# A change to a kernel

A Trainium2 kernel in raw Bass. Each change is traced through the code before it is run; then its result is given, and at the end why.

## The inputs

The reference program's inputs, by name, type and shape:

~~~text
x: float32 [2, 512, 128]
ctx_768: float32 [2, 154, 96]
L0_xattn_Wq: float32 [128, 128]
L0_xattn_bq: float32 [128]
L0_xattn_Wk: float32 [96, 128]
L0_xattn_bk: float32 [128]
L0_xattn_Wv: float32 [96, 128]
L0_xattn_bv: float32 [128]
L0_xattn_Wo: float32 [128, 128]
L0_xattn_bo: float32 [128]
L0_ffn_w_gate: int32 [384, 128]
L0_ffn_w_up: int32 [384, 128]
L0_ffn_w_down: int32 [128, 384]
L1_xattn_W_d2v: float32 [128, 96]
L1_xattn_b_d2v: float32 [128]
L1_xattn_W_img: float32 [128, 128]
L1_xattn_b_img: float32 [128]
L1_xattn_W_txt: float32 [128, 128]
L1_xattn_b_txt: float32 [128]
L1_xattn_W_att0: float32 [64, 128]
L1_xattn_b_att0: float32 [64]
L1_xattn_W_att1: float32 [64, 128]
L1_xattn_b_att1: float32 [64]
L1_xattn_W_f1: float32 [512, 256]
L1_xattn_b_f1: float32 [512]
L1_xattn_W_f2: float32 [128, 512]
L1_xattn_b_f2: float32 [128]
L1_ffn_sim_matrix: float32 [128, 16]
L1_ffn_gates: float32 [16]
L1_ffn_q_proj: float32 [16, 128, 128]
L1_ffn_k_proj: float32 [16, 128, 128]
L1_ffn_v_proj: float32 [16, 128, 128]
L1_ffn_o_proj: float32 [16, 128, 128]
~~~

## The kernel

This version passes the check below. Parts that the changes do not touch are left out, as marked.

~~~python
from contextlib import ExitStack
import concourse.bass as bass
from concourse import mybir
F32 = mybir.dt.float32
BF16 = mybir.dt.bfloat16
F32R = mybir.dt.float32r
I32 = mybir.dt.int32
ALU = mybir.AluOpType
ACT = mybir.ActivationFunctionType
AX = mybir.AxisListType
EPS_LN = 1e-5
CLAMP = 10000.0
MAGIC = 12582912.0
NEG = -1.0e30
R = 128
def build(nc, x, ctx_kv, Wq, bq, Wk, bk, Wv, bv, Wo, bo, w_gate, w_up, w_down,
          W_d2v, b_d2v, W_img, b_img, W_txt, b_txt, W_att0, b_att0, W_att1, b_att1,
          W_f1, b_f1, W_f2, b_f2, sim_matrix, gates, q_proj, k_proj, v_proj, o_proj, out):
    B, T, C = x.shape
    NK, CK = ctx_kv.shape[1:]
    NT = B * T // R
    TB = T // R
    H = 16
    D = C // H
    HG = 4
    NG = H // HG
    NX = 3
    NS = 4
    KM = R
    KT = NK - KM
    KP = 32
    KW = KM + KP
    HC = w_gate.shape[0] // R
    FC = W_f1.shape[0] // R
    E = sim_matrix.shape[1]
    HA = W_att0.shape[0]
    NC = B * NK
    SC0 = float(D) ** -0.5
    SC1 = float(C) ** -0.5
    with ExitStack() as stack:
        def sb(name, shape, dt=F32):
            return stack.enter_context(nc.sbuf_tensor(name, shape, dt))
# ... lines 43 to 48 stand in the diff
                sems[name] = stack.enter_context(nc.semaphore(name))
            return sems[name]
        def low_ready(m):
            if m < 2 * E:
# ... lines 53 to 55 left out
            return S("xlo"), 2 * E + (m - 2 * E) // 2 + 1
        PS = stack.enter_context(nc.psum_tensor("PS", [R, 8, 512], F32))
        def bank(k, n=512, off=0, rows=R):
            return PS[0:rows, k, off:off + n]
# ... lines 60 to 66 stand in the diff
        X = sb("X", [R, NT, C])
        XN = sb("XN", [R, NT, C])
        XNT = sb("XNT", [R, NT * R])
        XB = sb("XB", [R, NT, C])
# ... lines 71 to 74 left out
        SEL = sb("SEL", [96, E, R], BF16)
        WE = sb("WE", [R, E, 3, C])
        OE = sb("OE", [R, E, C])
        SIM = sb("SIM", [R, E])
        SIM2 = sb("SIM2", [R, E])
        simr = sb("simr", [R, E])
# ... lines 81 to 96 left out
        ctxT = eb("ctxT", [CK, B, NK])
        ctxTail = eb("ctxTail", [CK, B, HG, KP])
        Wq_s = eb("Wq_s", [R, C])
        Wk_s = eb("Wk_s", [CK, C])
        Wv_s = eb("Wv_s", [CK, C])
        Wo_s = eb("Wo_s", [R, C])
# ... lines 103 to 120 stand in the diff
        SG = eb("SG", [R, 2, T])
        HH = eb("HH", [R, HC, T])
        WL = [eb("WL0", [R, CK]), eb("WL1", [R, C]), eb("WL2", [R, C]), eb("WL3", [R, C]), eb("WL4", [R, C]),
              eb("WL5", [R, FC * 2 * C]), eb("WL6", [R, FC * R])]
        WQb = [eb(f"WQb{j}", list(WL[j].shape), BF16) for j in range(7)]
        WLt = eb("WLt", [R, FC * 2 * C], BF16)
        WQT = [eb("WQT0", [CK, R], BF16), eb("WQT1", [R, R], BF16), eb("WQT2", [R, R], BF16), eb("WQT3", [R, R], BF16),
               eb("WQT4", [R, R], BF16), eb("WQT5", [R, FC * 2, R], BF16), eb("WQT6", [R, FC, R], BF16)]
        wsum = eb("wsum", [R, 7])
        wsc = eb("wsc", [R, 7])
        wth = eb("wth", [R, 2, 7])
        amax = eb("amax", [R, 6])
# ... lines 133 to 140 left out
        IMG = eb("IMG", [R, NC])
        QI = eb("QI", [R, NC], BF16)
        KA = [eb(f"KA{l}", [R, B, NK]) for l in range(2)]
        KKm = [eb(f"KKm{l}", [R, B, R]) for l in range(2)]
        KKt = [eb(f"KKt{l}", [KT, B, R]) for l in range(2)]
        avg = eb("avg", [R, B])
        avga = eb("avga", [R, 2])
# ... lines 148 to 164 stand in the diff
        WEl = sb("WEl", [R, E, 3, C], F32R)
        OEh = sb("OEh", [R, E, C], F32R)
        OEl = sb("OEl", [R, E, C], F32R)
        XE = sb("XE", [R, NX, T])
        XEh = sb("XEh", [R, NX, T], F32R)
        XEl = sb("XEl", [R, NX, T], F32R)
        RWS = sb("RWS", [R, NT, 96], BF16)
# ... lines 172 to 175 left out
        AOT = sb("AOT", [R, NT * R])
# ... lines 177 to 187 left out
        def _(sp):
            for b in range(B):
                sp.dma_start(X[:, b * TB:(b + 1) * TB, :], x[b].rearrange("(i p) c -> p i c", p=R)).then_inc(S("ld_x"), 16)
            sp.dma_start(CM[:, :, :], ctx_kv[:, 0:KM, :].rearrange("b p c -> p b c")).then_inc(S("ld_ctx"), 16)
            sp.dma_start(CT[:, :, :], ctx_kv[:, KM:NK, :].rearrange("b p c -> p b c")).then_inc(S("ld_ctx"), 16)
# ... lines 193 to 195 left out
            for k, v in enumerate((bq, bk)):
                sp.dma_start(cols[:, k:k + 1], v.rearrange("(p o) -> p o", o=1)).then_inc(S("ld_attn"), 16)
            sp.dma_start(rows_b[:, 0, :], bv.rearrange("(o c) -> o c", o=1).to_broadcast([R, C])).then_inc(S("ld_attn"), 16)
            sp.dma_start(Wo_s[:, :], Wo).then_inc(S("ld_wo"), 16)
            sp.dma_start(rows_b[:, 1, :], bo.rearrange("(o c) -> o c", o=1).to_broadcast([R, C])).then_inc(S("ld_wo"), 16)
# ... lines 201 to 207 left out
                sp.dma_start(OE[:, s:s + 4, :], o_proj[s:s + 4].rearrange("e c h -> c e h")).then_inc(S("ld_oe"), 16)
            for b in range(B):
                sp.wait_ge(S("out_ready"), b + 1)
                sp.dma_start(out[b].rearrange("(i p) c -> p i c", p=R), X[:, b * TB:(b + 1) * TB, :]).then_inc(S("st_out"), 16)
# ... lines 212 to 270 stand in the diff
            ln_rstd(4)
            for b in range(B):
                sl = slice(b * TB, (b + 1) * TB)
                rsqrt(rn[:, sl], ssq[:, sl], vare[:, sl], 1e-12, S("ssq"), S("rn"), TB * (b + 1), R)
            def low_part(m):
# ... lines 276 to 278 left out
                pool.tensor_tensor(XEl[:, m % NX, :], XE[:, m % NX, :], XEh[:, m % NX, :].bitcast(F32), ALU.subtract).then_inc(S("xlo_gpsimd"), 1)
            for e in range(E):
                pool.wait_ge(S("w_hi"), e + 1)
                pool.tensor_tensor(WEl[:, e, :, :], WE[:, e, :, :], WEh[:, e, :, :].bitcast(F32), ALU.subtract).then_inc(S("w_lo"), 1)
            for e in range(0, E, 4):
                pool.wait_ge(S("o_hi"), e // 4 + 1)
                pool.tensor_tensor(OEl[:, e:e + 4, :], OE[:, e:e + 4, :], OEh[:, e:e + 4, :].bitcast(F32), ALU.subtract).then_inc(S("o_lo"), 1)
# ... lines 286 to 288 left out
        def _(act):
            for j, w in enumerate((W_d2v, W_img, W_txt, W_att0, W_att1)):
                act.dma_start(WL[j][0:w.shape[0], :], w).then_inc(S("ld_wl"), 16)
            act.dma_start(WL[5][:, :].rearrange("p (k c) -> p k c", k=FC), W_f1.rearrange("(k p) c -> p k c", p=R)).then_inc(S("ld_wl"), 16)
            act.dma_start(WL[6][:, :], W_f2).then_inc(S("ld_wl"), 16)
            for k, v in enumerate((b_d2v, b_img, b_txt)):
                act.dma_start(cols[:, 2 + k:3 + k], v.rearrange("(p o) -> p o", o=1)).then_inc(S("ld_bl"), 16)
            for k, v in enumerate((b_att0, b_att1)):
                for d in range(2):
                    act.dma_start(cols[d * HA:(d + 1) * HA, 5 + k:6 + k], v.rearrange("(p o) -> p o", o=1)).then_inc(S("ld_bl"), 16)
            with nc.allow_non_contiguous_dma(reason="a bias of 512 values, one per partition and chunk"):
                act.dma_start(bfc[:, :], b_f1.rearrange("(k p) -> p k", p=R)).then_inc(S("ld_bl"), 16)
# ... lines 301 to 306 stand in the diff
                if n < NT * NG:
                    act.wait_ge(S("shifted"), n + 1)
                    if n >= 2:
                        act.wait_ge(S("probs_turned"), n - 1)
# ... lines 311 to 316 stand in the diff
                    if m >= 2:
                        act.wait_ge(S("pv"), m - 1)
                    act.activation(PT0[:, m % 2, :], PS[:, 4:6, :].rearrange("p a b -> p (a b)")[:, 0:(HG + 1) * R],
                                   ACT.Copy).then_inc(S("probsT"), 1)
# ... lines 321 to 325 left out
            for l in range(2):
# ... lines 327 to 329 left out
                for i in range(NT):
                    act.activation(P1[:, i, :], PS[:, i // 2, (i % 2) * NK:(i % 2 + 1) * NK], ACT.Exp, bias=nm1[:, i:i + 1],
                                   scale=SC1, accum_out=den1[:, i:i + 1]).then_inc(S("p1"), 1)
                act.wait_ge(S("p1_turned"), 2 * (l + 1))
                for b in range(B):
                    act.activation(PX1[:, b * T:(b + 1) * T], bank(6 + b, rows=KT), ACT.Copy).then_inc(S("p1_tail"), 1)
            act.wait_ge(S("f1b"), 1)
            for n in range(B * FC):
                b, k = divmod(n, FC)
                act.wait_ge(S("h_sum"), n + 1)
                act.activation(HT[:, k, b * T:(b + 1) * T], bank(n % 4), ACT.Relu, bias=f1b[:, k, b:b + 1],
                               scale=osc[:, 5:6]).then_inc(S("h"), 1)
            act.wait_ge(S("sc"), 6)
            for k in range(FC):
                act.activation(HT[:, k, :], HT[:, k, :], ACT.Copy, scale=rinv[:, 5:6], bias=MAGIC).then_inc(S("h_rnd"), 1)
# ... lines 345 to 351 left out
            def high_part(m):
# ... lines 353 to 355 left out
                act.activation(XEh[:, m % NX, :], XE[:, m % NX, :], ACT.Copy).then_inc(S("xhi"), 1)
            def weight_high(e):
                act.activation(WEh[:, e, :, :], WE[:, e, :, :], ACT.Copy).then_inc(S("w_hi"), 1)
            def causal_scalar(b, t):
                k0 = 3 * b
                if 1 <= t < TB + 1:
# ... lines 362 to 366 left out
                    act.activation(PCT[:, n % 2, 0:(q + 1) * R], bank(k0 + 1, (q + 1) * R), ACT.Copy).then_inc(S("pcT"), 1)
                if t < TB:
# ... lines 369 to 372 left out
                    act.activation(PC[:, n % 2, 0:(t + 1) * R], bank(k0, (t + 1) * R), ACT.Exp, bias=cnm[:, n:n + 1],
                                   scale=SC1, accum_out=cden[:, n:n + 1]).then_inc(S("pc"), 1)
                if t == 0:
                    act.wait_ge(S("v_turned"), b + 1)
                    act.activation(VV[:, b * TB:(b + 1) * TB, :].rearrange("p i c -> p (i c)"), bank(k0 + 2), ACT.Copy).then_inc(S("vv"), 1)
# ... lines 378 to 383 left out
            for m in range(4 * E):
# ... lines 385 to 389 left out
                if ph == 1 and e % 4 == 0:
                    act.activation(OEh[:, e:e + 4, :], OE[:, e:e + 4, :], ACT.Copy).then_inc(S("o_hi"), 1)
                if ph in (1, 2) and e == 0:
                    b = ph - 1
                    act.wait_ge(S("expert"), m)
                    act.activation(qkT[:, 0, b * T:(b + 1) * T], bank(3 * b), ACT.Copy).then_inc(S("qkv_out"), 1)
                    if b:
                        act.wait_ge(S("v_turned"), b)
                    act.activation(VC[:, :], bank(3 * b + 2), ACT.Copy).then_inc(S("qkv_out"), 1)
                if ph in (1, 2) and 1 <= e <= TB + 4:
                    causal_scalar(ph - 1, e - 1)
                if ph == 3 and e == 0:
                    act.wait_ge(S("expert"), m)
                    act.activation(OC[:, :], bank(0), ACT.Copy).then_inc(S("oc"), 1)
            act.wait_ge(S("expert"), 4 * E)
            act.wait_ge(S("oc_turned"), 1)
            act.activation(OC[:, :], bank(1), ACT.Copy).then_inc(S("oc"), 1)
        @block.tensor
        def _(pe):
            def turn(dst, src, n=R, idn=ident):
                return pe.transpose(dst, src, idn[0:n, 0:n])
            def ln_turn(stage, banks):
                for b in range(B):
                    for i in range(TB):
                        t = b * TB + i
# ... lines 415 to 421 stand in the diff
                last = turn(bank(0, KT, b * NK + KM, CK), CT[:, b, :], KT)
            last.then_inc(S("ctxT_ps"), 1)
            ln_turn(1, [1, 2])
            pe.wait_ge(S("ld_attn"), 16 * 6)
            pe.wait_ge(S("ctxT"), 3)
            pe.matmul(bank(3, NC), Wk_s[:, :], ctxT[:, :, :].rearrange("p b k -> p (b k)"), start=True, stop=True).then_inc(S("k_ps"), 1)
            for b in range(B):
                pe.matmul(bank(4, C, b * C), ctxT[:, b, 0:KM], Wv_s[:, :], start=True, stop=True)
                last = pe.matmul(bank(5, C, b * C), ctxTail[:, b, :, :].rearrange("p j k -> p (j k)"), Wv_s[:, :], start=True, stop=True)
            last.then_inc(S("v_ps"), 1)
# ... lines 432 to 453 stand in the diff
                if n >= 1:
                    pe.wait_ge(S("probsT"), n)
                for j in range(HG):
                    turn(bank(4, R, j * R), P0[:, n % 2, j * KM:(j + 1) * KM])
                turn(bank(5, R), P0[:, n % 2, HG * KM:]).then_inc(S("probs_turned"), 1)
            def pv(n):
                i, g = divmod(n, NG)
# ... lines 461 to 465 left out
                pe.matmul(bank(6, HG * w, g * HG * w), PT0[:, n % 2, HG * R:], VT[:, b, g, :, :].rearrange("p j d -> p (j d)"),
                          start=True, stop=False, skip_group_check=True)
                for j in range(HG):
                    last = pe.matmul(bank(6, w, (g * HG + j) * w), PT0[:, n % 2, j * R:(j + 1) * R], VM[:, b, g * HG + j, :],
                                     start=False, stop=j == HG - 1, skip_group_check=True)
                last.then_inc(S("pv"), 1)
            def turn_heads(i):
# ... lines 473 to 478 stand in the diff
                pe.matmul(bank(7, C, R), OT[:, :], Wo_s[:, :], start=True, stop=True).then_inc(S("attn"), 1)
# ... lines 480 to 485 stand in the diff
                    pv(n - 4)
                if n >= 9 and (n - 9) % NG == 0 and (n - 9) // NG < NT:
                    turn_heads((n - 9) // NG)
                if n >= 11 and (n - 11) % NG == 0:
                    project((n - 11) // NG)
# ... lines 491 to 506 left out
            def column_turn(k):
                pe.wait_ge(S("amax"), k + 1)
                pe.transpose(bank(6, R, 0, 1), amax[:, k:k + 1], ident[:, :]).then_inc(S("mxT"), 1)
            def spread(k):
                pe.wait_ge(S("mxr"), k + 1)
                pe.matmul(bank(6, 1), ones[0:1, :], grow[0:1, k:k + 1], start=True, stop=True).then_inc(S("mxb"), 1)
# ... lines 513 to 515 left out
            def context_step(t):
# ... lines 517 to 520 left out
                if t == 2:
                    pe.wait_ge(S("qx0"), 1)
                    pe.matmul(bank(7, NC), WQT[0][:, :], QC[:, :], start=True, stop=True).then_inc(S("bn0"), 1)
                if t == 5:
                    pe.wait_ge(S("qx1"), 1)
                    pe.matmul(bank(7, NC), WQT[1][:, :], QV[:, :], start=True, stop=True).then_inc(S("bn1"), 1)
                if t == 8:
                    pe.wait_ge(S("qx2"), 1)
                    for l in range(2):
                        pe.matmul(bank(7 - l, NC), WQT[3 + l][:, :], QI[:, :], start=True, stop=True).then_inc(S("bn_kv"), 1)
                if t == 9:
                    pe.wait_ge(S("ka"), 2)
                    for l in range(2):
                        for b in range(B):
                            turn(bank(6, R, (2 * l + b) * R), KA[l][:, b, 0:KM])
# ... lines 536 to 542 stand in the diff
                    if t == 0:
                        if b:
                            pe.wait_ge(S("ln2_XT"), b)
                        for i in range(TB):
# ... lines 547 to 570 left out
            for b in range(B):
# ... lines 572 to 574 left out
                pe.matmul(bank(b), WQT[2][:, :], QX[:, b * T:(b + 1) * T], start=True, stop=True).then_inc(S("bn_txt"), 1)
            for l in range(2):
# ... lines 577 to 587 left out
                for b in range(B):
# ... lines 589 to 591 left out
                    pe.matmul(bank(b), KKt[l][:, b, :], PX1[:, b * T:(b + 1) * T], start=False, stop=True).then_inc(S("upd"), 1)
# ... lines 593 to 597 left out
            for n in range(B * FC):
# ... lines 599 to 602 left out
                pe.matmul(bank(n % 4), WQT[5][:, 2 * k, :], QX[:, b * T:(b + 1) * T], start=True, stop=True).then_inc(S("h_sum"), 1)
            spread_max(5)
            pe.wait_ge(S("qh"), FC)
# ... lines 606 to 616 left out
            def weights_row(m):
# ... lines 618 to 620 left out
                pe.matmul(bank(6 + m % 2), SEL[:, e, :], RWT[:, b * T:(b + 1) * T], start=True, stop=True).then_inc(S("wrow"), 1)
# ... lines 622 to 679 left out
                        last = turn(bank(k0 + 1, R, i * R), AO[:, b * TB + i, :])
                    last.then_inc(S("aoT_ps"), 1)
            pe.wait_ge(S("rw_parts"), 1)
            for i in range(NT):
# ... lines 684 to 690 stand in the diff
                ph, e = divmod(m, E)
                if m + 3 < 4 * E:
                    weights_row(m + 3)
                expert(m)
# ... lines 695 to 700 left out
        def _(v):
            chain = [0]
            def link(ins):
                chain[0] += 1
                ins.then_inc(S("v_chain"), 1)
                v.wait_ge(S("v_chain"), chain[0])
# ... lines 707 to 717 left out
            def ln_out(stage, b, k):
                v.wait_ge(S(f"ln{stage}_T"), b + 1)
                v.tensor_copy(XNT[:, b * T:(b + 1) * T], bank(k)).then_inc(S(f"ln{stage}_XT"), 1)
# ... lines 721 to 736 left out
            for b in range(B):
                v.tensor_copy(ctxTail[:, b, :, 0:KT], cps[:, b, KM:NK].unsqueeze(1).to_broadcast([CK, HG, KT])).then_inc(S("ctxT"), 1)
            for b in range(B):
                for i in range(b * TB, (b + 1) * TB):
                    ln_norm(1, i)
            for b in range(B):
# ... lines 743 to 753 stand in the diff
                v.tensor_tensor(VM[:, b, :, 0:D], bank(4, C, b * C).rearrange("p (h d) -> p h d", h=H), bvr, ALU.add)
                for j in range(HG):
                    q = slice(j * KP, (j + 1) * KP)
                    src = bank(5, C, b * C).rearrange("p (g j d) -> p g j d", g=NG, j=HG)
# ... lines 758 to 786 stand in the diff
                    v.wait_ge(S("probs"), n - NS + 1)
                src = PS[:, 2 * (n % 2):2 * (n % 2) + 2, 0:2 * NK]
                v.tensor_scalar(SCL[:, n % NS, :, :].rearrange("p (a h) k -> p a (h k)", a=2), src, CLAMP, -CLAMP, ALU.min, ALU.max)\
                    .then_inc(S("clipped"), 1)
            def row_max(n):
                v.wait_ge(S("clipped"), n + 1)
                v.tensor_reduce(mx[:, n % NS, :], SCL[:, n % NS, :, :], AX.X, ALU.max).then_inc(S("rowmax"), 1)
            def normalise(i):
                v.wait_ge(S("pv"), NG * (i + 1))
# ... lines 796 to 799 left out
                v.tensor_tensor(ON[:, :, :], o[:, :, 0:D], rec0[:, :].unsqueeze(2).to_broadcast([R, H, D]), ALU.mult).then_inc(S("on"), 1)
            def take_heads(i):
                v.wait_ge(S("oT_ps"), i + 1)
                v.tensor_copy(OT[:, :], bank(7, R)).then_inc(S("oT"), 1)
            def add_residual(i):
                v.wait_ge(S("attn"), i + 1)
                v.tensor_tensor(X[:, i, :], bank(7, C, R), XB[:, i, :], ALU.add).then_inc(S("x1"), 1)
                v.wait_ge(S("x1"), i + 1)
                ln_stats(2, i)
            def ternary(j):
                rws = HA if j in (3, 4) else R
                w = WL[j].shape[1]
                link(v.tensor_scalar(WLt[0:rws, 0:w], WL[j][0:rws, :], wth[0:rws, 1, j:j + 1], None, ALU.is_lt))
                v.scalar_tensor_tensor(WQb[j][0:rws, :], WL[j][0:rws, :], wth[0:rws, 0, j:j + 1], WLt[0:rws, 0:w],
                                       ALU.is_gt, ALU.subtract).then_inc(S("wter"), 1)
                v.wait_ge(S("wter"), j + 1)
            for n in range(NT * NG + 8):
                if n >= 8 and (n - 8) % NG == 0 and (n - 8) // NG < NT:
                    normalise((n - 8) // NG)
                if n < NT * NG:
                    clip(n)
                if 1 <= n <= NT * NG:
                    row_max(n - 1)
                if n >= 10 and (n - 10) % NG == 0 and (n - 10) // NG < NT:
# ... lines 824 to 831 stand in the diff
                ln_norm(2, i)
            v.wait_ge(S("ld_ffn"), 48)
            v.tensor_scalar(WGf[:, :, :, :].rearrange("p a k c -> p (a k c)"), WGi[:, :, :, :].rearrange("p a k c -> p (a k c)"),
                            1.0 / 127.0, None, ALU.mult).then_inc(S("wg_f"), 1)
# ... lines 836 to 849 left out
            v.tensor_copy(WQT[5][:, :, :].rearrange("p k c -> p (k c)"), bview(6, FC * 2 * R, 0)).then_inc(S("wterT"), 1)
            v.tensor_copy(WQT[6][:, :, :].rearrange("p k c -> p (k c)"), bview(7, FC * R, 0)).then_inc(S("wterT"), 1)
# ... lines 852 to 854 left out
            def largest(k):
                v.wait_ge(S("mxT"), k + 1)
                v.tensor_reduce(grow[0:1, k:k + 1], bank(6, R, 0, 1), AX.X, ALU.max).then_inc(S("mxr"), 1)
            def step_size(k):
                v.wait_ge(S("mxb"), k + 1)
                link(v.tensor_scalar(isc[:, k:k + 1], bank(6, 1), 1e-8, 1.0 / 127.0, ALU.max, ALU.mult))
                v.reciprocal(rinv[:, k:k + 1], isc[:, k:k + 1]).then_inc(S("sc"), 1)
                v.wait_ge(S("sc"), k + 1)
# ... lines 863 to 870 stand in the diff
                if t in (0, 3, 6):
                    largest(t // 3)
                if t == 1:
                    step_size(0)
                    quantise(QC[:, :], cT, rounded[0:CK, 0:NC], 0, S("qx0"))
                    link(v.tensor_tensor(osc[:, 0:1], isc[:, 0:1], wsc[:, 0:1], ALU.mult))
                if t == 2:
                    v.wait_ge(S("bn0"), 1)
                    link(v.tensor_scalar(VIS[:, :], bank(7, NC), osc[:, 0:1], cols[:, 2:3], ALU.mult, ALU.add))
                    v.tensor_reduce(amax[:, 1:2], VIS[:, :], AX.X, ALU.max, apply_absolute_value=True).then_inc(S("amax"), 1)
# ... lines 881 to 884 left out
                if t == 5:
                    v.wait_ge(S("bn1"), 1)
                    link(v.tensor_scalar(IMG[:, :], bank(7, NC), osc[:, 1:2], cols[:, 3:4], ALU.mult, ALU.add))
                    v.tensor_reduce(amax[:, 2:3], IMG[:, :], AX.X, ALU.max, apply_absolute_value=True).then_inc(S("amax"), 1)
# ... lines 889 to 895 left out
                if t == 8:
                    for l in range(2):
                        v.wait_ge(S("bn_kv"), l + 1)
                        v.tensor_scalar(KA[l][:, :, :].rearrange("p b k -> p (b k)"), bank(7 - l, NC), osc[:, 3 + l:4 + l],
                                        cols[:, 5 + l:6 + l], ALU.mult, ALU.add).then_inc(S("ka"), 1)
# ... lines 901 to 905 left out
            for b in range(B):
                for t in range(HC + 2):
                    if t == 0:
                        v.wait_ge(S("ln2_T"), b + 1)
                        v.tensor_copy(XNT[:, b * T:(b + 1) * T], bank(4)).then_inc(S("ln2_XT"), 1)
                    elif t <= HC:
# ... lines 912 to 916 left out
                        v.tensor_tensor(HH[:, k, :], SG[:, n % 2, :], bank(2 * (n % 2) + 1), ALU.mult).then_inc(S("hid"), 1)
                    else:
                        v.wait_ge(S("ffn"), b + 1)
                        xb = X[:, b * TB:(b + 1) * TB, :].rearrange("p i c -> p (i c)")
                        v.tensor_tensor(xb, xb, bank(5), ALU.add).then_inc(S("x2"), 1)
# ... lines 922 to 925 left out
            for i in range(NT):
                ln_norm(3, i)
            v.wait_ge(S("ln3_xn"), NT)
# ... lines 929 to 935 stand in the diff
            v.wait_ge(S("ln3_XT"), 2)
            for b in range(B):
                sl = slice(b * T, (b + 1) * T)
                quantise(QX[:, sl], XNT[:, sl], RND[:, sl], 3, S("qx3"))
            for b in range(B):
                v.wait_ge(S("bn_txt"), b + 1)
                v.tensor_scalar(FT[:, b * T:(b + 1) * T], bank(b), osc[:, 2:3], cols[:, 4:5], ALU.mult, ALU.add).then_inc(S("fused"), 1)
            for l in range(2):
                v.wait_ge(S("s1"), l + 1)
                link(v.tensor_reduce(mx1[:, :], PS[:, 0:4, 0:2 * NK].rearrange("p a (i k) -> p a i k", i=2), AX.X, ALU.max))
                v.tensor_scalar(nm1[:, :], mx1[:, :], -SC1, None, ALU.mult).then_inc(S("nm1"), 1)
                for i in range(NT):
                    v.wait_ge(S("p1"), l * NT + i + 1)
                    link(v.reciprocal(rd1[:, i:i + 1], den1[:, i:i + 1]))
                    v.tensor_scalar(P1[:, i, :], P1[:, i, :], rd1[:, i:i + 1], 0.1, ALU.mult, ALU.mult).then_inc(S("p1n"), 1)
                for b in range(B):
                    v.wait_ge(S("p1_turned"), 2 * l + b + 1)
                    v.tensor_copy(PM1[:, b * T:(b + 1) * T], bank(4 + b)).then_inc(S("p1_main"), 1)
                for b in range(B):
                    v.wait_ge(S("upd"), 2 * l + b + 1)
                    ft = FT[:, b * T:(b + 1) * T]
                    v.tensor_tensor(ft, ft, bank(b), ALU.add).then_inc(S("fused"), 1)
# ... lines 958 to 960 left out
            v.tensor_reduce(amax[:, 4:5], avga[:, :], AX.X, ALU.max).then_inc(S("amax"), 1)
# ... lines 962 to 965 left out
            for b in range(B):
                sl = slice(b * T, (b + 1) * T)
                quantise(QX[:, sl], FT[:, sl], RND[:, sl], 4, S("qx4"))
            v.wait_ge(S("bn_avg"), 1)
            for k in range(FC):
                last = v.tensor_scalar(f1b[:, k, :], bank(5, B, k * B), osc[:, 5:6], bfc[:, k:k + 1], ALU.mult, ALU.add)
            last.then_inc(S("f1b"), 1)
            v.wait_ge(S("h"), B * FC)
            v.tensor_reduce(amax[:, 5:6], HT[:, :, :].rearrange("p k t -> p (k t)"), AX.X, ALU.max).then_inc(S("amax"), 1)
            largest(5)
            step_size(5)
            link(v.tensor_tensor(osc[:, 6:7], isc[:, 5:6], wsc[:, 6:7], ALU.mult))
# ... lines 978 to 984 stand in the diff
                link(v.scalar_tensor_tensor(X[:, sl, :].rearrange("p i c -> p (i c)"), bank(b), osc[:, 6:7],
                                            XB[:, sl, :].rearrange("p i c -> p (i c)"), ALU.mult, ALU.add))
                for i in range(b * TB, (b + 1) * TB):
# ... lines 988 to 1018 left out
            v.tensor_tensor(g2[:, :, :], g2[:, :, :], wide(r1[:, :]), ALU.subtract).then_inc(S("gshift"), 1)
# ... lines 1020 to 1023 left out
            v.tensor_tensor(RW[:, :, :], g3[:, :, :], wide(r1[:, :]), ALU.mult).then_inc(S("rw"), 1)
            v.wait_ge(S("rw"), 1)
            rws = [RWS[:, :, 32 * k:32 * k + E] for k in range(3)]
# ... lines 1027 to 1030 left out
            v.tensor_tensor(rws[2], g1[:, :, :], rws[1], ALU.subtract).then_inc(S("rw_parts"), 1)
            v.wait_ge(S("rwT_ps"), 1)
            v.tensor_copy(RWT[:, :], bank(6).bitcast(BF16)[0:96, :]).then_inc(S("rwT"), 1)
            def weigh(m):
                ph = m // E
                b = ph % 2
                src = XNT if ph < 2 else AOT
# ... lines 1038 to 1042 left out
                v.tensor_tensor(XE[:, m % NX, :], src[:, b * T:(b + 1) * T], bank(6 + m % 2), ALU.mult).then_inc(S("xe"), 1)
            def low_part(m):
# ... lines 1045 to 1049 left out
                v.tensor_tensor(XEl[:, m % NX, :], XE[:, m % NX, :], XEh[:, m % NX, :].bitcast(F32), ALU.subtract).then_inc(S("xlo"), 1)
# ... lines 1051 to 1067 left out
            def add_out(b):
                v.wait_ge(S("oc_turned"), b + 1)
                xb = X[:, b * TB:(b + 1) * TB, :].rearrange("p i c -> p (i c)")
# ... lines 1071 to 1094 left out
def kernel(**inputs):
# ... lines 1096 to 1105 left out
    shape = tuple(inputs['x'].shape)
# ... lines 1107 to 1110 left out
~~~

## The check

Each version is built for the chip and then run in the instruction-level simulator with its race detector on. The run must end, and the outputs must be finite and agree with the reference within bounds. A version can fail by a data race, a semaphore race, a deadlock, NaN or inf, wrong values, a read of memory that it has not written, or a refusal by the build. The simulator fills memory that was never written with NaN and refuses most reads of bytes that still belong to an earlier tile. The race detector takes semaphore waits and drains, with what follows from them, as order. Queue order serves between TensorE's matmuls and transposes, except in the row-tile case below; on another engine it does not order a compute instruction's write after an earlier compute instruction's read, whatever the distance. It also counts as data races, when nothing orders them, two engines on one PSUM bank and 32-partition quadrant, reads included; two matmuls from different row tiles of one tiling mode into one bank and quadrant; and two Pool instructions in which different Q7 cores both read or both write the same 16 partitions, the cores being counted from each operand's start partition. A wait on an engine's compute instruction covers its earlier compute instructions. Most reads of SBUF or PSUM bytes last written under another tensor's name are refused, padding included.

## Change 1, to the kernel above

~~~diff
--- before.py
+++ after.py
@@ -43,6 +43,9 @@
         early = ExitStack()
         def eb(name, shape, dt=F32):
             return early.enter_context(nc.sbuf_tensor(name, shape, dt))
+        attn_only = ExitStack()
+        def ab(name, shape, dt=F32):
+            return attn_only.enter_context(nc.sbuf_tensor(name, shape, dt))
         sems = {}
         def S(name):
             if name not in sems:
@@ -60,7 +63,7 @@
         ident = sb("ident", [R, R])
         identb = sb("identb", [R, R], BF16)
         ones = sb("ones", [R, R])
-        headmask = sb("headmask", [R, H])
+        headmask = sb("headmask", [R, HG])
         causal = sb("causal", [R, R])
         down16 = sb("down16", [R, E])
         half = sb("half", [R, NT])
@@ -103,18 +106,6 @@
         cols = eb("cols", [R, 8])
         bfc = eb("bfc", [R, FC])
         rows_b = eb("rows_b", [R, 3, C])
-        QT = eb("QT", [R, NT * R])
-        KTs = eb("KTs", [R, B, NK])
-        KBD = eb("KBD", [R, B, H, NK])
-        VM = eb("VM", [R, B, H, D + 1])
-        VT = eb("VT", [R, B, NG, HG, D + 1])
-        SCL = eb("SCL", [R, NS, HG, NK])
-        mx = eb("mx", [R, NS, HG])
-        P0 = eb("P0", [R, 2, HG * KW])
-        PT0 = eb("PT0", [R, 2, (HG + 1) * R])
-        rec0 = eb("rec0", [R, H])
-        ON = eb("ON", [R, H, D])
-        OT = eb("OT", [R, R])
         WGi = eb("WGi", [R, 3, HC, C], I32)
         WGf = eb("WGf", [R, 3, HC, C])
         WGT = eb("WGT", [R, 3, HC, R])
@@ -148,17 +139,37 @@
         avgr = eb("avgr", [R, B])
         QA = eb("QA", [R, B], BF16)
         f1b = eb("f1b", [R, FC, B])
+        QT = ab("QT", [R, NT * R])
+        QTh = ab("QTh", [R, NT * R], F32R)
+        QTl = ab("QTl", [R, NT * R], F32R)
+        QS = ab("QS", [R, NG, NT * R], F32R)
+        KTs = ab("KTs", [R, B, NK])
+        KTh = ab("KTh", [R, B, NK], F32R)
+        KTl = ab("KTl", [R, B, NK], F32R)
+        KS = ab("KS", [R, NG, B, NK], F32R)
+        KBD = ab("KBD", [R, B, NG, HG, NK], F32R)
+        STACK = ab("STACK", [R, NG, 10, KP], F32R)
+        VM = ab("VM", [R, B, H, D + 1])
+        VT = ab("VT", [R, B, NG, HG, D + 1])
+        SCL = ab("SCL", [R, NS, HG, NK])
+        mx = ab("mx", [R, NS, HG])
+        P0 = ab("P0", [R, 2, HG * KW])
+        PT0 = ab("PT0", [R, 2, (HG + 1) * R])
+        rec0 = ab("rec0", [R, H])
+        ON = ab("ON", [R, H, D])
+        OT = ab("OT", [R, R])
+        attn_only.close()
         FT = eb("FT", [R, NT * R])
         RND = eb("RND", [R, NT * R])
         QX = eb("QX", [R, NT * R], BF16)
         QH = eb("QH", [R, FC, NT * R], BF16)
-        HT = KBD[:, :, :, :].rearrange("p b h k -> p (b h k)")[:, 0:FC * NT * R].rearrange("p (k t) -> p k t", k=FC)
+        HT = eb("HT", [R, FC, NT * R])
         mx1 = eb("mx1", [R, NT])
         nm1 = eb("nm1", [R, NT])
         den1 = eb("den1", [R, NT])
         rd1 = eb("rd1", [R, NT])
-        P1 = SCL[:, 0:NT // HG, :, :].rearrange("p a h k -> p (a h) k")
-        PM1 = QT
+        P1 = eb("P1", [R, NT, NK])
+        PM1 = eb("PM1", [R, NT * R])
         PX1 = eb("PX1", [KT, NT * R])
         early.close()
         WEh = sb("WEh", [R, E, 3, C], F32R)
@@ -212,59 +223,66 @@
             sp.wait_ge(S("st_out"), 16 * B)
         @block.gpsimd
         def _(pool):
-            pool.memset(ident[:, :], 0.0).then_inc(S("c0"), 1)
-            pool.memset(ones[:, :], 1.0).then_inc(S("c0"), 1)
-            pool.memset(headmask[:, :], 1.0).then_inc(S("c0"), 1)
-            pool.memset(causal[:, :], 0.0).then_inc(S("c0"), 1)
-            pool.memset(half[:, :], -0.5).then_inc(S("c0"), 1)
-            pool.wait_ge(S("c0"), 5)
-            pool.affine_select(out=ident[:, :], in_=ident[:, :], compare_op=ALU.not_equal, fill=1.0, base=0,
-                               pattern=[[-1, R]], channel_multiplier=1).then_inc(S("c1"), 1)
-            pool.affine_select(out=headmask[:, :], in_=headmask[:, :], compare_op=ALU.is_ge, fill=0.0, base=0,
-                               pattern=[[-D, H]], channel_multiplier=1).then_inc(S("c1"), 1)
-            pool.wait_ge(S("c1"), 2)
-            pool.affine_select(out=headmask[:, :], in_=headmask[:, :], compare_op=ALU.is_ge, fill=0.0, base=D - 1,
-                               pattern=[[D, H]], channel_multiplier=-1).then_inc(S("consts"), 1)
+            chain = [0]
+            def link(ins):
+                chain[0] += 1
+                ins.then_inc(S("p_chain"), 1)
+                pool.wait_ge(S("p_chain"), chain[0])
+            pool.memset(ident[:, :], 0.0).then_inc(S("p_chain"), 1)
+            pool.memset(ones[:, :], 1.0).then_inc(S("p_chain"), 1)
+            pool.memset(headmask[:, :], 1.0).then_inc(S("p_chain"), 1)
+            pool.memset(causal[:, :], 0.0).then_inc(S("p_chain"), 1)
+            chain[0] += 4
+            link(pool.memset(half[:, :], -0.5))
+            link(pool.affine_select(out=ident[:, :], in_=ident[:, :], compare_op=ALU.not_equal, fill=1.0, base=0,
+                                    pattern=[[-1, R]], channel_multiplier=1))
+            pool.tensor_copy(identb[:, :], ident[:, :]).then_inc(S("consts"), 1)
+            for c in range(4):
+                hm = headmask[c * KP:(c + 1) * KP, :]
+                link(pool.affine_select(out=hm, in_=hm, compare_op=ALU.is_ge, fill=0.0, base=0,
+                                        pattern=[[-D, HG]], channel_multiplier=1))
+                link(pool.affine_select(out=hm, in_=hm, compare_op=ALU.is_ge, fill=0.0, base=D - 1,
+                                        pattern=[[D, HG]], channel_multiplier=-1))
             pool.affine_select(out=causal[:, :], in_=causal[:, :], compare_op=ALU.is_ge, fill=NEG, base=0,
                                pattern=[[-1, R]], channel_multiplier=1).then_inc(S("consts"), 1)
-            pool.tensor_copy(identb[:, :], ident[:, :]).then_inc(S("consts"), 1)
             pool.iota(down16[:, :], pattern=[[-1, E]], base=E, channel_multiplier=0,
                       allow_small_or_imprecise_dtypes=True).then_inc(S("consts"), 1)
-            pool.memset(SEL[:, :, :], 0.0).then_inc(S("sel0"), 1)
-            pool.wait_ge(S("sel0"), 1)
-            for k in range(3):
-                part = SEL[32 * k:32 * k + 32, :, :]
-                pool.affine_select(out=part, in_=part, compare_op=ALU.not_equal, fill=1.0, base=0,
-                                   pattern=[[-1, E], [0, R]], channel_multiplier=1).then_inc(S("sel"), 1)
-                pool.wait_ge(S("sel"), k + 1)
             def rsqrt(dst, src, tmp, eps, ready, done, k, n):
                 pool.wait_ge(ready, k)
-                pool.tensor_scalar(tmp, src, 1.0, eps, ALU.mult, ALU.add).then_inc(S("p_eps"), 1)
-                cnt[0] += 1
-                pool.wait_ge(S("p_eps"), cnt[0])
+                link(pool.tensor_scalar(tmp, src, 1.0, eps, ALU.mult, ALU.add))
                 pool.tensor_tensor(dst, tmp, half[0:n, 0:1].to_broadcast(list(dst.shape)) if dst.shape[1] > NT else
                                    half[0:n, 0:dst.shape[1]], ALU.pow).then_inc(done, 1)
-            cnt = [0]
             def ln_batch(stage, b):
                 sl = slice(b * TB, (b + 1) * TB)
                 rsqrt(rstd[:, sl], mv[:, sl, 1], vare[:, sl], EPS_LN, S(f"ln{stage}_var"), S(f"ln{stage}_rstd"), b + 1, R)
             def ln_rstd(stage):
                 for b in range(B):
                     ln_batch(stage, b)
-            pool.wait_ge(S("consts"), 4)
+            pool.wait_ge(S("consts"), 3)
             ln_rstd(1)
+            def spread_keys(b, g):
+                pool.tensor_tensor(KBD[:, b, g, :, :], KS[:, g, b, :].unsqueeze(1).to_broadcast([R, HG, NK]).bitcast(F32),
+                                   headmask[:, :].unsqueeze(2).to_broadcast([R, HG, NK]), ALU.mult).then_inc(S("kbd_gpsimd"), 1)
+            link(pool.memset(SEL[:, :, :], 0.0))
+            for k in range(3):
+                part = SEL[32 * k:32 * k + 32, :, :]
+                link(pool.affine_select(out=part, in_=part, compare_op=ALU.not_equal, fill=1.0, base=0,
+                                        pattern=[[-1, E], [0, R]], channel_multiplier=1))
+            for g in (1, 3):
+                pool.wait_ge(S("k_stack"), g + 1)
+                spread_keys(0, g)
             for n in range(NT * NG):
                 pool.wait_ge(S("rowmax"), n + 1)
                 pool.tensor_tensor(SCL[:, n % NS, :, :], SCL[:, n % NS, :, :], mx[:, n % NS, :].unsqueeze(2).to_broadcast([R, HG, NK]),
                                    ALU.subtract).then_inc(S("shifted"), 1)
+                if n in (3, 5, 7, 9):
+                    spread_keys(1, (n - 3) // 2)
                 if n == NG * TB + 8:
                     ln_batch(2, 0)
             pool.wait_ge(S("sim_sum"), 1)
-            pool.tensor_scalar(SIM2[:, :], SIM2[:, :], 1.0, 1e-12, ALU.mult, ALU.add).then_inc(S("p_sim"), 1)
-            pool.wait_ge(S("p_sim"), 1)
+            link(pool.tensor_scalar(SIM2[:, :], SIM2[:, :], 1.0, 1e-12, ALU.mult, ALU.add))
             for k in range(0, E, NT):
-                pool.tensor_tensor(simr[:, k:k + NT], SIM2[:, k:k + NT], half[:, :], ALU.pow).then_inc(S("p_sim"), 1)
-            pool.wait_ge(S("p_sim"), 1 + E // NT)
+                link(pool.tensor_tensor(simr[:, k:k + NT], SIM2[:, k:k + NT], half[:, :], ALU.pow))
             pool.tensor_tensor(SIMN[:, :], SIM[:, :], simr[:, :], ALU.mult).then_inc(S("simn"), 1)
             ln_batch(2, 1)
             ln_rstd(3)
@@ -301,6 +319,24 @@
             act.dma_start(rows_b[:, 2, :], b_f2.rearrange("(o c) -> o c", o=1).to_broadcast([R, C])).then_inc(S("ld_bl"), 16)
             act.dma_start(SIM[:, :], sim_matrix).then_inc(S("ld_sim"), 16)
             act.dma_start(sigg[:, :], gates.rearrange("(o c) -> o c", o=1).to_broadcast([R, E])).then_inc(S("ld_sim"), 16)
+            act.wait_ge(S("consts"), 1)
+            for k, keep in enumerate((1, 1, 0, 0, 1, 1, 0, 1, 0, 1)):
+                last = act.activation(STACK[:, :, k, :], ident[:, :].rearrange("p (g q) -> p g q", g=NG), ACT.Copy, scale=float(keep))
+            last.then_inc(S("stack"), 1)
+            def query_stack(b, g, k):
+                act.wait_ge(S("q_stack"), NG * b + g + 1)
+                act.activation(QS[:, g, b * T:(b + 1) * T], bank(k), ACT.Copy).then_inc(S("qs"), 1)
+            act.wait_ge(S("keys"), 1)
+            act.activation(KTh[:, :, :], KTs[:, :, :], ACT.Copy).then_inc(S("k_hi"), 1)
+            for b in range(B):
+                act.wait_ge(S("q"), b + 1)
+                act.activation(QTh[:, b * T:(b + 1) * T], QT[:, b * T:(b + 1) * T], ACT.Copy).then_inc(S("q_hi"), 1)
+                if b == 0:
+                    for g in range(NG):
+                        act.wait_ge(S("k_stack_ps"), g + 1)
+                        act.activation(KS[:, g, :, :].rearrange("p b k -> p (b k)"), bank(g, NC), ACT.Copy).then_inc(S("k_stack"), 1)
+            for g in range(NG):
+                query_stack(0, g, 4 + g)
             act.wait_ge(S("ld_sim"), 32)
             act.activation(sigg[:, :], sigg[:, :], ACT.Exp, scale=-1.0).then_inc(S("gate_exp"), 1)
             for n in range(NT * NG + 2):
@@ -311,6 +347,9 @@
                     act.activation(P0[:, n % 2, 0:HG * KM].rearrange("p (j k) -> p j k", j=HG), SCL[:, n % NS, :, 0:KM], ACT.Exp)
                     act.activation(P0[:, n % 2, HG * KM:].rearrange("p (j k) -> p j k", j=HG)[:, :, 0:KT], SCL[:, n % NS, :, KM:NK],
                                    ACT.Exp).then_inc(S("probs"), 1)
+                if n < NG // 2:
+                    query_stack(1, 2 * n, 7)
+                    query_stack(1, 2 * n + 1, 7)
                 if n >= 1 and n - 1 < NT * NG:
                     m = n - 1
                     act.wait_ge(S("probs_turned"), m + 1)
@@ -415,7 +454,7 @@
                         pe.wait_ge(S(f"ln{stage}_xn"), t + 1)
                         last = turn(bank(banks[b], R, i * R), XN[:, t, :])
                     last.then_inc(S(f"ln{stage}_T"), 1)
-            pe.wait_ge(S("consts"), 4)
+            pe.wait_ge(S("consts"), 3)
             pe.wait_ge(S("ld_ctx"), 32)
             for b in range(B):
                 turn(bank(0, KM, b * NK, CK), CM[:, b, :])
@@ -432,22 +471,39 @@
             for b in range(B):
                 pe.wait_ge(S("ln1_XT"), b + 1)
                 pe.matmul(bank(6 + b), Wq_s[:, :], XNT[:, b * T:(b + 1) * T], start=True, stop=True).then_inc(S("q_ps"), 1)
-            pe.wait_ge(S("wabs"), 1)
-            pe.matmul(bank(3, 7), ones[:, :], wsum[:, :], start=True, stop=True).then_inc(S("wsum_ps"), 1)
-            pe.matmul(bank(4, E), ones[:, :], SIM2[:, :], start=True, stop=True).then_inc(S("simsum_ps"), 1)
-            pe.wait_ge(S("sim_sum"), 1)
-            pe.wait_ge(S("kbd"), 2)
+            def stack_rows(k, n, g, blocks, hi, lo):
+                pe.matmul(bank(k, n), STACK[:, g, blocks[0]:blocks[0] + 4, :].rearrange("p c q -> p (c q)"), hi, start=True, stop=False)
+                return pe.matmul(bank(k, n), STACK[:, g, blocks[1]:blocks[1] + 4, :].rearrange("p c q -> p (c q)"), lo, start=False, stop=True)
+            def stack_queries(b, g, k):
+                pe.wait_ge(S("q_lo"), b + 1)
+                sl = slice(b * T, (b + 1) * T)
+                stack_rows(k, T, g, (5, 6), QTh[:, sl], QTl[:, sl]).then_inc(S("q_stack"), 1)
+            pe.wait_ge(S("stack"), 1)
+            pe.wait_ge(S("k_lo"), 1)
+            for g in range(NG):
+                stack_rows(g, NC, g, (0, 2), KTh[:, :, :].rearrange("p b k -> p (b k)"),
+                           KTl[:, :, :].rearrange("p b k -> p (b k)")).then_inc(S("k_stack_ps"), 1)
             pe.wait_ge(S("vaug"), 1)
+            pe.wait_ge(S("q"), B)
+            for g in range(NG):
+                stack_queries(0, g, 4 + g)
             pe.wait_ge(S("ld_wo"), 32)
             def scores(n):
                 i, g = divmod(n, NG)
                 b = i // TB
-                pe.wait_ge(S("q"), b + 1)
+                if i % TB == 0:
+                    pe.wait_ge(S("qs"), NG * b + g + 1)
+                    if b == 0:
+                        pe.wait_ge(S("k_stack"), NG)
+                    if b == 0 and g % 2 == 0:
+                        pe.wait_ge(S("kbd"), g // 2 + 1)
+                    else:
+                        pe.wait_ge(S("kbd_gpsimd"), (g + 1) // 2 if b == 0 else NG // 2 + g + 1)
                 if n >= 2:
                     pe.wait_ge(S("clipped"), n - 1)
                 for a in range(2):
-                    last = pe.matmul(bank(2 * (n % 2) + a, 2 * NK), QT[:, i * R:(i + 1) * R],
-                                     KBD[:, b, HG * g + 2 * a:HG * g + 2 * a + 2, :].rearrange("p h k -> p (h k)"), start=True, stop=True)
+                    last = pe.matmul(bank(2 * (n % 2) + a, 2 * NK), QS[:, g, i * R:(i + 1) * R],
+                                     KBD[:, b, g, 2 * a:2 * a + 2, :].rearrange("p h k -> p (h k)"), start=True, stop=True)
                 last.then_inc(S("scores"), 1)
             def turn_probs(n):
                 pe.wait_ge(S("probs"), n + 1)
@@ -473,6 +529,8 @@
                 pe.wait_ge(S("on"), i + 1)
                 if i >= 1:
                     pe.wait_ge(S("x1"), i)
+                else:
+                    pe.wait_ge(S("sim_sum"), 1)
                 turn(bank(7, R), ON[:, :, :].rearrange("p h d -> p (h d)")).then_inc(S("oT_ps"), 1)
             def project(i):
                 pe.wait_ge(S("oT"), i + 1)
@@ -480,6 +538,14 @@
             for n in range(NT * NG + 8):
                 if n < NT * NG:
                     scores(n)
+                if n < NG:
+                    pe.wait_ge(S("qs"), NG + n)
+                    stack_queries(1, n, 7)
+                if n == 6:
+                    pe.wait_ge(S("wabs"), 1)
+                    pe.wait_ge(S("qs"), 2 * NG)
+                    pe.matmul(bank(7, 7), ones[:, :], wsum[:, :], start=True, stop=True)
+                    pe.matmul(bank(7, E, R), ones[:, :], SIM2[:, :], start=True, stop=True).then_inc(S("sums_ps"), 1)
                 if 3 <= n < NT * NG + 3:
                     turn_probs(n - 3)
                 if 4 <= n < NT * NG + 4:
@@ -536,7 +602,6 @@
                             last = turn(bank(7, R, (2 * l + b) * R, KT), KA[l][:, b, KM:NK])
                     last.then_inc(S("kk_ps"), 1)
             pe.wait_ge(S("wterT"), 3)
-            pe.wait_ge(S("wsc"), 1)
             pe.wait_ge(S("wgT"), 3)
             for b in range(B):
                 for t in range(HC + 2):
@@ -684,7 +749,6 @@
                 last = turn(bank(6).bitcast(BF16)[0:96, i * R:(i + 1) * R], RWS[:, i, :], R, identb)
             last.then_inc(S("rwT_ps"), 1)
             pe.wait_ge(S("rwT"), 1)
-            pe.wait_ge(S("sel"), 3)
             for m in range(3):
                 weights_row(m)
             for m in range(4 * E):
@@ -743,11 +807,10 @@
                 ln_out(1, b, 1 + b)
             v.wait_ge(S("ld_attn"), 16 * 6)
             v.wait_ge(S("k_ps"), 1)
-            v.wait_ge(S("consts"), 4)
-            link(v.tensor_scalar(KTs[:, :, :].rearrange("p b k -> p (b k)"), bank(3, NC), cols[:, 1:2], None, ALU.add))
-            for b in range(B):
-                v.tensor_tensor(KBD[:, b, :, :], KTs[:, b, :].unsqueeze(1).to_broadcast([R, H, NK]),
-                                headmask[:, :].unsqueeze(2).to_broadcast([R, H, NK]), ALU.mult).then_inc(S("kbd"), 1)
+            v.tensor_scalar(KTs[:, :, :].rearrange("p b k -> p (b k)"), bank(3, NC), cols[:, 1:2], None, ALU.add).then_inc(S("keys"), 1)
+            for b in range(B):
+                v.wait_ge(S("q_ps"), b + 1)
+                v.tensor_scalar(QT[:, b * T:(b + 1) * T], bank(6 + b), cols[:, 0:1], SC0, ALU.add, ALU.mult).then_inc(S("q"), 1)
             v.wait_ge(S("v_ps"), 1)
             bvr = rows_b[:, 0, :].rearrange("p (h d) -> p h d", h=H)
             for b in range(B):
@@ -758,29 +821,33 @@
                     last = v.tensor_tensor(VT[q, b, :, j, 0:D], src[q, :, j, :],
                                            rows_b[:, 0, :].rearrange("p (g j d) -> p g j d", g=NG, j=HG)[q, :, j, :], ALU.add)
             last.then_inc(S("vaug"), 1)
-            for b in range(B):
-                v.wait_ge(S("q_ps"), b + 1)
-                v.tensor_scalar(QT[:, b * T:(b + 1) * T], bank(6 + b), cols[:, 0:1], SC0, ALU.add, ALU.mult).then_inc(S("q"), 1)
+            v.wait_ge(S("k_hi"), 1)
+            v.tensor_tensor(KTl[:, :, :], KTs[:, :, :], KTh[:, :, :].bitcast(F32), ALU.subtract).then_inc(S("k_lo"), 1)
+            for b in range(B):
+                sl = slice(b * T, (b + 1) * T)
+                v.wait_ge(S("q_hi"), b + 1)
+                v.tensor_tensor(QTl[:, sl], QT[:, sl], QTh[:, sl].bitcast(F32), ALU.subtract).then_inc(S("q_lo"), 1)
+            v.wait_ge(S("consts"), 3)
+            for g in (0, 2):
+                v.wait_ge(S("k_stack"), g + 1)
+                v.tensor_tensor(KBD[:, 0, g, :, :], KS[:, g, 0, :].unsqueeze(1).to_broadcast([R, HG, NK]).bitcast(F32),
+                                headmask[:, :].unsqueeze(2).to_broadcast([R, HG, NK]), ALU.mult).then_inc(S("kbd"), 1)
             v.wait_ge(S("ld_wo"), 32)
-            v.tensor_tensor(XB[:, :, :], X[:, :, :], rows_b[:, 1, :].unsqueeze(1).to_broadcast([R, NT, C]), ALU.add).then_inc(S("xb"), 1)
-            v.wait_ge(S("xb"), 1)
-            v.wait_ge(S("ld_wl"), 16 * 7)
-            v.wait_ge(S("ld_sim"), 32)
-            v.wait_ge(S("ld_bl"), 16 * 9)
-            for j in range(7):
-                rws = HA if j in (3, 4) else R
-                v.tensor_reduce(wsum[0:rws, j:j + 1], WL[j][0:rws, :], AX.X, ALU.add, apply_absolute_value=True)
-            v.tensor_tensor(SIM2[:, :], SIM[:, :], SIM[:, :], ALU.mult).then_inc(S("wabs"), 1)
-            v.wait_ge(S("wsum_ps"), 1)
-            for j in range(7):
-                rws = HA if j in (3, 4) else R
-                last = v.tensor_scalar(wsc[:, j:j + 1], bank(3, 1, j), 1.0 / (rws * WL[j].shape[1]), 1e-5, ALU.mult, ALU.max)
-            last.then_inc(S("wsc"), 1)
-            v.wait_ge(S("wsc"), 1)
-            v.tensor_scalar(wth[:, 0, :], wsc[:, :], 0.5, None, ALU.mult)
-            v.tensor_scalar(wth[:, 1, :], wsc[:, :], -0.5, None, ALU.mult).then_inc(S("wth"), 1)
-            v.wait_ge(S("simsum_ps"), 1)
-            v.tensor_copy(SIM2[:, :], bank(4, E)).then_inc(S("sim_sum"), 1)
+            link(v.tensor_tensor(XB[:, :, :], X[:, :, :], rows_b[:, 1, :].unsqueeze(1).to_broadcast([R, NT, C]), ALU.add))
+            def magnitudes(js):
+                for j in js:
+                    rws = HA if j in (3, 4) else R
+                    last = v.tensor_reduce(wsum[0:rws, j:j + 1], WL[j][0:rws, :], AX.X, ALU.add, apply_absolute_value=True)
+                return last
+            def mean_magnitudes():
+                v.wait_ge(S("sums_ps"), 1)
+                for j in range(7):
+                    rws = HA if j in (3, 4) else R
+                    last = v.tensor_scalar(wsc[:, j:j + 1], bank(7, 1, j), 1.0 / (rws * WL[j].shape[1]), 1e-5, ALU.mult, ALU.max)
+                link(last)
+                v.tensor_scalar(wth[:, 0, :], wsc[:, :], 0.5, None, ALU.mult)
+                link(v.tensor_scalar(wth[:, 1, :], wsc[:, :], -0.5, None, ALU.mult))
+                v.tensor_copy(SIM2[:, :], bank(7, E, R)).then_inc(S("sim_sum"), 1)
             def clip(n):
                 v.wait_ge(S("scores"), n + 1)
                 if n >= NS:
@@ -824,8 +891,20 @@
                     take_heads((n - 10) // NG)
                 if n >= 11 and (n - 11) % NG == 0:
                     add_residual((n - 11) // NG)
-                if n % 4 == 1 and n // 4 < 7:
-                    ternary(n // 4)
+                if n == 1:
+                    v.wait_ge(S("ld_wl"), 16 * 7)
+                    v.wait_ge(S("ld_sim"), 32)
+                    v.wait_ge(S("ld_bl"), 16 * 9)
+                    v.tensor_tensor(SIM2[:, :], SIM[:, :], SIM[:, :], ALU.mult)
+                    magnitudes(range(5))
+                if n == 2:
+                    magnitudes((5,))
+                if n == 3:
+                    magnitudes((6,)).then_inc(S("wabs"), 1)
+                if n == 6:
+                    mean_magnitudes()
+                if n >= 9 and n % 3 == 0 and (n - 9) // 3 < 7:
+                    ternary((n - 9) // 3)
                 if NG * TB + 11 <= n < NG * TB + 11 + TB:
                     ln_norm(2, n - NG * TB - 11)
             for i in range(TB, NT):
@@ -863,8 +942,7 @@
             def quantise(dst, src, tmp, k, done):
                 link(v.tensor_scalar(tmp, src, rinv[0:src.shape[0], k:k + 1], MAGIC, ALU.mult, ALU.add))
                 v.tensor_scalar(dst, tmp, MAGIC, 127.0, ALU.subtract, ALU.min).then_inc(done, 1)
-            v.memset(amax[:, :], 0.0).then_inc(S("am0"), 1)
-            v.wait_ge(S("am0"), 1)
+            link(v.memset(amax[:, :], 0.0))
             cT = ctxT[:, :, :].rearrange("p b k -> p (b k)")
             v.tensor_reduce(amax[0:CK, 0:1], cT, AX.X, ALU.max, apply_absolute_value=True).then_inc(S("amax"), 1)
             def context_step(t):
@@ -929,7 +1007,7 @@
             v.tensor_reduce(amax[:, 3:4], XN[:, :, :].rearrange("p i c -> p (i c)"), AX.X, ALU.max, apply_absolute_value=True).then_inc(S("amax"), 1)
             for b in range(B):
                 ln_out(3, b, b)
-            v.tensor_tensor(XB[:, :, :], X[:, :, :], rows_b[:, 2, :].unsqueeze(1).to_broadcast([R, NT, C]), ALU.add).then_inc(S("xb"), 1)
+            link(v.tensor_tensor(XB[:, :, :], X[:, :, :], rows_b[:, 2, :].unsqueeze(1).to_broadcast([R, NT, C]), ALU.add))
             largest(3)
             step_size(3)
             link(v.tensor_tensor(osc[:, 2:3], isc[:, 3:4], wsc[:, 2:3], ALU.mult))
@@ -978,7 +1056,6 @@
             for k in range(FC):
                 v.wait_ge(S("h_rnd"), k + 1)
                 v.tensor_scalar(QH[:, k, :], HT[:, k, :], MAGIC, 127.0, ALU.subtract, ALU.min).then_inc(S("qh"), 1)
-            v.wait_ge(S("xb"), 2)
             for b in range(B):
                 v.wait_ge(S("bn_f2"), b + 1)
                 sl = slice(b * TB, (b + 1) * TB)
~~~

### Trace

1. Diff in order.
- `attn_only` stack and `ab` allocator are added. `headmask` shrinks from [R,H] to [R,HG].
- QT to OT move into `ab`. New F32R buffers: QTh, QTl, QS, KTh, KTl, KS, KBD, STACK. `attn_only.close()` then lets FT, RND, QX, QH, HT, P1, PM1, PX1 lie over them. HT, P1, PM1 lose their aliases.
- Pool: one chain `p_chain`. `consts` counts 3. SEL is built later. `spread_keys` writes part of KBD.
- ACT: builds STACK, KTh, QTh, KS, QS, reading banks 0-7.
- PE: `stack_rows` into banks 0-3, queries into 4-7, batch 1 queries and the sums into bank 7. `scores` gets new waits.
- Vector: `keys`, `q`, `k_lo`, `q_lo`, `kbd`. Magnitudes move inside the loop, and `ternary` runs from n=9 to n=27.
- Waits removed: `sel`, `wsc`, `xb`, `am0`, `wth`.

2. Constants. NG=4, HG=4, KP=32, D=8. `bfc` holds 512 values, so FC=4. The code fits B=2, T=512, TB=4, NT=8, E=16, C=128. KT is between 1 and 32.

3. Is the stacking algebra right? The keep list is 1,1,0,0,1,1,0,1,0,1. Keys take blocks 0-3 = 1,1,0,0 for hi and 2-5 = 0,0,1,1 for lo, giving rows Kh,Kh,Kl,Kl. Queries take 5-8 = 1,0,1,0 for hi and 6-9 = 0,1,0,1 for lo, giving Qh,Ql,Qh,Ql. The row products sum to (Qh+Ql)(Kh+Kl). Each output row selects channel g*32+q from `ident` columns g*32+q. The values agree.

4. Headmask: per quadrant, p-8h>=0 and 7-p+8h>=0 keep h=p//8. SEL uses the same channel count from the slice's start. KBD[g,h] therefore keeps the eight channels of head 4g+h in all four blocks.

5. Pool start. Four memsets raise `p_chain` to 4, the linked one waits for 5, and the ident select waits for 6. `identb` is copied after that. The quadrant slices after the first use Q7 cores 0-1 on partitions that cores 2-7 served in the memset. Each select is linked, and a wait covers earlier Pool instructions, so no two overlap. SEL's memset and its three parts are linked too.

6. Can ACT's `consts`>=1 be met by another increment? The `identb` copy is followed by eight linked selects before the causal increment, so it completes first. `ident` is ready by then. Other readers wait for 3, the whole count.

7. SEL on PE without the `sel` wait: `spread_keys` comes after the SEL links, and `scores(1)` waits `kbd_gpsimd`>=1. That is well before `weights_row`.

8. Banks before the loop. Bank 0 was read for ctxT, closed by `ctxT`>=3. Banks 1-2 close by `ln1_XT`. Bank 3 is read for KTs before the vector engine issues KTl, so `k_lo` closes it. Banks 4-5 close by `vaug`, and 6-7 by `pe.wait_ge(S("q"), B)`. Scores into 0-3 wait `k_stack`>=4.

9. Cycle before the loop? Vector gives `keys`, `q` 1 and 2, and `vaug`, then waits `k_hi`. ACT gives `k_hi`, then `q_hi` 1, then waits `k_stack_ps`. PE needs `stack` and `k_lo`. Vector gives `k_lo` without `q_hi` 2. ACT then copies four KS and gives `q_hi` 2. Vector gives `q_lo` 2 and PE stacks batch 0. The order is acyclic.

10. PE loop, first trips. n=0: `scores(0)` needs qs 1, kbd 1, k_stack 4; then qs>=4 and q_stack becomes 5. n=1: `scores(1)`, then qs>=5. ACT reaches that copy after `shifted` 1, which needs clip(0) and row_max(0). Vector does clip(1) first, needing `scores(1)`, already issued. ACT's second copy needs q_stack 6, which PE gives once qs is 5. n=2: `scores(2)` needs clipped 1, then qs>=6 and q_stack 7. n=3: clipped 2, qs>=7, q_stack 8, then `turn_probs(0)`. ACT's n=1 trip takes copies 7 and 8 before waiting `probs_turned` 1, which PE can give. No cycle.

11. KBD waits. b=0: kbd 1, gpsimd 1, kbd 2, gpsimd 2. b=1, n=16..19: gpsimd 3..6, issued by Pool at n=3,5,7,9. KS for b=1 was written under `k_stack`>=4, which Pool already waited for. Later i reuse complete buffers.

12. Banks in the loop. `turn_probs(0)` writes 4-5 after qs>=7, later than their copies. pv uses bank 6 from n=4. Bank 7 holds query stacks until qs 8. At n=6 PE waits wabs 1 and qs 8, then writes columns 0-6 and 128-143. The second start clears bits, not data, as the Trainium skill's PSUM page states. Vector at n=6 has `scores(6)` available and waits `sums_ps`, which follows. `turn_heads(0)` at n=9 waits `sim_sum`, after every bank 7 read.

13. SIM2: squared at n=1, read by PE under `wabs`, overwritten after `sums_ps`, read by Pool after `sim_sum`. `wsc` and `wth` are both linked. `ternary` runs for n=9,12,...,27 with j=0..6, all seven, after `mean_magnitudes` and `ld_wl`.

14. PE's `wsc` wait dropped: PE reads no `wsc` in the printed lines and bank 3 no longer carries sums. `xb` becomes a link on the same vector queue, so the later X update reads finished XB.

15. Overlay after close. FT, RND, QX, QH lie over QT, QTh, QTl and QS. PE has finished reading those by the last `attn`, which vector waits for before later writes. HT, P1, PM1, PX1 lie over QS, keys, KS and KBD. Pool's KS reads finished before `kbd_gpsimd` 6, which PE consumed. ACT writes HT after `h_sum`. Each new name is written before it is read: P1 by Exp, PM1 and PX1 by the copies, HT by Relu.

16. Late buffers lie over shifted early ones. WEl waits `w_hi`, after Pool passed the ln4 and ssq waits. The wait before `weight_high` and the clearing of RWS are left out, so they are not judged.

17. Legality. Every F32R operand is written as F32R by ACT, vector or Pool. Moving sizes are 2*NK and 512. Pool touches only SBUF. KBD's inputs on vector both start at partition 0. Semaphores: thirteen added, twelve removed.

18. Space. `ab` holds 248*NK + about 47,500 bytes, in place of about 200*NK + 17,700 plus the 22.5 KB of FT, RND, QX, QH and PX1 that now share it. Growth is near 14 KB if NK is about 150. Several buffers are left out, so the total cannot be formed. This stays a risk of refusal.

19. Weighing. No printed line leaves a race, a cycle or a wrong value. The riskiest access is bank 7, shared by query stacks, sums and head turns. It is closed by `pe.wait_ge(S("qs"), NG + n)`, `pe.wait_ge(S("qs"), 2 * NG)` and `pe.wait_ge(S("sim_sum"), 1)`. What remains is space and the shifted late overlay. The forecast is a pass.

Verdict before the run: it passes the check (chance of passing: 75 in 100).

### Result

The version passed the check.

## Why change 1 passed

A near version failed with a data race:

~~~text
PsumBankConflict: PSUM bank conflict (core 0): DVE READ(PS) and the earlier PE WRITE(PS) both use PSUM bank 7, partitions 0-31, and nothing orders them: the earlier instruction is PE instruction #84 and engine DVE is only synchronized with PE instructions through #83.
Prior Instruction I-1129 :  PE Matmult out=[dt.float32@PS_set+3712:[[4096, 128], [1, 16]]] in=[dt.float32@SIM2_set:[[16, 128], [1, 16]], dt.float32@ones_set:[[128, 128], [1, 128]]] start_tensor_calc=True stop_tensor_calc=True tile_size=(128, 128) tile_position=(0, 0)  update:S[simsum_ps]++1
[cut]
~~~

From that version to this one:

~~~diff
--- before.py
+++ after.py
@@ -545,6 +545,6 @@
                     pe.wait_ge(S("wabs"), 1)
                     pe.wait_ge(S("qs"), 2 * NG)
-                    pe.matmul(bank(7, 7), ones[:, :], wsum[:, :], start=True, stop=True).then_inc(S("wsum_ps"), 1)
-                    pe.matmul(bank(7, E, R), ones[:, :], SIM2[:, :], start=True, stop=True).then_inc(S("simsum_ps"), 1)
+                    pe.matmul(bank(7, 7), ones[:, :], wsum[:, :], start=True, stop=True)
+                    pe.matmul(bank(7, E, R), ones[:, :], SIM2[:, :], start=True, stop=True).then_inc(S("sums_ps"), 1)
                 if 3 <= n < NT * NG + 3:
                     turn_probs(n - 3)
@@ -841,5 +841,5 @@
                 return last
             def mean_magnitudes():
-                v.wait_ge(S("wsum_ps"), 1)
+                v.wait_ge(S("sums_ps"), 1)
                 for j in range(7):
                     rws = HA if j in (3, 4) else R
@@ -848,5 +848,4 @@
                 v.tensor_scalar(wth[:, 0, :], wsc[:, :], 0.5, None, ALU.mult)
                 link(v.tensor_scalar(wth[:, 1, :], wsc[:, :], -0.5, None, ALU.mult))
-                v.wait_ge(S("simsum_ps"), 1)
                 v.tensor_copy(SIM2[:, :], bank(7, E, R)).then_inc(S("sim_sum"), 1)
             def clip(n):
~~~

The place most easily broken is bank 7 at n == 6. Two matmuls write it, `bank(7, 7)` and then `bank(7, E, R)`, and the vector engine reads the first result in `mean_magnitudes`. The checker's rule is per bank and 32-partition quadrant, not per column, and the Trainium skill's PSUM page says the same of the hardware: different addresses in one bank and quadrant still collide.

The near version gave each matmul its own semaphore. `v.wait_ge(S("wsum_ps"), 1)` ordered the reads of columns 0 to 6 after the first matmul only, while the second could still be writing columns 128 to 143. The message names that second matmul: `PS_set+3712` is 7 * 512 + 128, its update is `simsum_ps`, and DVE was synchronized only through PE #83, with the writer at #84.

In the passing version the only increment, `sums_ps`, sits on the second matmul. The vector engine waits for it before its first read, and a wait on a compute instruction covers the earlier compute instructions of that engine, so both writes are over. The kernel before the change used two semaphores safely because the sums went to separate banks, `bank(3, 7)` and `bank(4, E)`. `pe.wait_ge(S("sim_sum"), 1)` then holds the first head turn back until the last vector read of the sums. Behaviour on a chip is not run.

The trace in hindsight. The forecast was right. Step 12 came nearest: it lists columns 0-6 and 128-143 and the wait on `sums_ps`, but uses that wait against a deadlock. It never says that the increment must be on the second matmul to keep reads of the first result off the bank. Step 19 names bank 7 but credits only the `qs` and `sim_sum` waits.

Step 1 is false in "Waits removed: `sel`, `wsc`, `xb`, `am0`, `wth`": for `wth` the printed diff removes only an increment.

The pass settles the space doubt of step 18 as far as the build goes, and under the checker the late overlay of step 16, which rested on left-out lines.

To carry over. When results that had separate PSUM banks are packed into one bank, check that the first read of any of them, by another engine, waits for the last matmul that writes that bank and quadrant, or that each matmul it does not wait for itself waits for that read, even where the columns are disjoint.
